# A change to a kernel

A Trainium2 kernel in Tile for eight cores. Each change is traced through the code before it is run; then its result is given, and at the end why.

## The inputs

From the reference program:

~~~python
kernel_name = 'mk_adj_ffn_d1_adj_256_b664ec'
~~~

The reference program's inputs, by name, type and shape, before any split over the cores:

~~~text
x: bfloat16 [3327, 256]
adj: bfloat16 [3327, 3327]
L0_gnn_W: bfloat16 [256, 256]
L0_gnn_We: bfloat16 [8, 1]
L0_gnn_be: bfloat16 [8]
L0_gnn_a_src: bfloat16 [8, 32]
L0_gnn_a_dst: bfloat16 [8, 32]
L0_gnn_Wr: bfloat16 [256, 256]
L0_gnn_br: bfloat16 [256]
L0_ffn_ln1_w: bfloat16 [256]
L0_ffn_ln2_w: bfloat16 [256]
L0_ffn_wq: bfloat16 [256, 256]
L0_ffn_wk: bfloat16 [128, 256]
L0_ffn_wv: bfloat16 [128, 256]
L0_ffn_wo: bfloat16 [256, 256]
L0_ffn_router_w: bfloat16 [8, 256]
L0_ffn_w1: bfloat16 [8, 682, 256]
L0_ffn_w2: bfloat16 [8, 256, 682]
L0_ffn_w3: bfloat16 [8, 682, 256]
~~~

## The kernel

This version passes the check below. Parts that the changes do not touch are left out, as marked.

~~~python
import ml_dtypes
import numpy as np
from concourse import mybir, bass
import concourse.tile as tile
F32, F16, BF16 = mybir.dt.float32, mybir.dt.float16, mybir.dt.bfloat16
U16, U32 = mybir.dt.uint16, mybir.dt.uint32
ALU = mybir.AluOpType
ACT = mybir.ActivationFunctionType
AX = mybir.AxisListType
N, NPAD, M, P, T, C = 3327, 3328, 416, 104, 4, 256
KS = 6
K1 = KS + 1
# ... lines 13 to 15 left out
CAP = 160
GROUPS = [list(range(8))]
# ... lines 18 to 22 left out
def _rope_const():
# ... lines 24 to 26 left out
    for c in range(8):
# ... lines 28 to 30 left out
        for hf in range(2):
            out[c, hf * 64:hf * 64 + 32, 0] = cs
            out[c, hf * 64 + 32:hf * 64 + 64, 0] = cs
            out[c, hf * 64:hf * 64 + 32, 1] = -sn
            out[c, hf * 64 + 32:hf * 64 + 64, 1] = sn
# ... lines 36 to 44 left out
def kernel(tc, ins, outs):
# ... lines 46 to 50 left out
    V, S, G, PE, SY = nc.vector, nc.scalar, nc.gpsimd, nc.tensor, nc.sync
# ... lines 52 to 67 left out
    from contextlib import ExitStack
    with ExitStack() as st:
# ... lines 70 to 73 left out
        xt = ct("xt", [P, T, C], BF16)
        xv = x[0:3320, :].rearrange("(m r) c -> r m c", r=8)
        SY.dma_start(out=xt[:, 0:3, :], in_=xv[bass.ds(pid, 1), 0:312, :].rearrange("o (t p) c -> (o p) t c", p=P))
        SY.dma_start(out=xt[0:103, 3, :], in_=xv[bass.ds(pid, 1), 312:415, :].rearrange("o p c -> (o p) c"))
        SY.dma_start(out=xt[103:104, 3, :], in_=x[bass.ds(lastr, 1), :])
        wn = ct("n_L0_gnn_W", [128, 2, C], BF16)
        S.dma_start(out=wn[:], in_=ins["L0_gnn_W"][:, :].rearrange("(a p) c -> p a c", p=128))
        cp = ct("cp", [128, 128 + 128 + 2 * NV + 16 + CAP], F32)
        S.dma_start(out=cp[:], in_=cpack_d[:, :])
# ... lines 83 to 87 left out
        S.dma_start(out=asd[:, 0, :], in_=ins["L0_gnn_a_dst"][:, :].flatten().rearrange("(a p) -> p a", p=128))
        S.dma_start(out=asd[:, 1, :], in_=ins["L0_gnn_a_src"][:, :].flatten().rearrange("(a p) -> p a", p=128))
        iot = ct("iot", [P, CAP], F16)
        G.tensor_copy(iot[:], cp[0:P, 272 + 2 * NV:])
        idh = ct("idh", [128, 128], F16)
# ... lines 93 to 95 left out
        idb = ct("idb", [128, 128], BF16)
        V.tensor_copy(idb[:], ident)
# ... lines 98 to 106 left out
        ones_r = ct("ones_r", [1, 128], BF16)
        V.memset(ones_r[:], 1.0)
# ... lines 109 to 123 left out
        xbase = nc.dram_tensor("xbase", [P, T * C], F32)
        x1 = ct("x1", [P, T, C], F32)
        y = ct("y", [P, T, C], F32)
        x2 = ct("x2", [P, T, C], F32)
        fl16 = ct("fl16", [P, T, C], F16)
        msk = ct("msk", [P, T, 8], BF16)
        wts = ct("wts", [P, T, 8], F32)
        hhL = ct("hhL", [128, 2, M], F16)
        hhT = ct("hhT", [128, 2, M], F16)
        wqT = ct("wqT", [128, 2, 4, 2, 64], BF16)
        wqR = ct("wqR", [128, 2, 4, 2, 64], BF16)
        wkT = ct("wkT", [128, 2, 2, 2, 64], BF16)
        wkR = ct("wkR", [128, 2, 2, 2, 64], BF16)
        wvT = ct("wvT", [128, 2, 128], BF16)
        woT = ct("woT", [128, 2, 256], BF16)
        rwT = ct("rwT", [128, 2, 8], F32)
        vaug = ct("vaug", [128, NKT, 2, 192], F16)
        kall = ct("kall", [128, 2, NKT, 8, 16], F16)
        ko = ct("ko", [128, 2, M], F16)
# ... lines 143 to 145 left out
        def rsqrt_act(dst, src, eps, tmp):
            S.activation(tmp, src, ACT.Ln, bias=eps)
            S.activation(dst, tmp, ACT.Exp, scale=-0.5)
        def route(t, yT, pl_, pp_):
            ps = pp_.tile([P, 256], F32, name="pao", tag="pao")
            for g in range(2):
                PE.matmul(ps[:], lhsT=yT[:, g, t * P:(t + 1) * P], rhs=woT[:, g, :], start=(g == 0), stop=(g == 1))
# ... lines 153 to 162 left out
            S.copy(fl16[:, t, :], fl[:])
# ... lines 164 to 170 left out
            for ck in range(2):
                PE.matmul(pl[:], lhsT=flf[:, ck, :], rhs=rwT[:, ck, :], start=(ck == 0), stop=(ck == 1))
# ... lines 173 to 180 left out
            S.activation(ex[:], lg[:], ACT.Exp, bias=sm[:, 0:1], accum_out=sm[:, 1:2])
# ... lines 182 to 186 left out
        def store(fall):
            SY.dma_start(out=out[0:2496, :].rearrange("(t p r) c -> p t (r c)", t=3, p=P), in_=fall[:, 0:3, :, :].rearrange("p t r c -> p t (r c)"))
            S.dma_start(out=out[2496:2496 + 824, :].rearrange("(p r) c -> p (r c)", r=8), in_=fall[0:103, 3, :, :].rearrange("p r c -> p (r c)"))
            S.dma_start(out=out[3320:3327, :].rearrange("(o r) c -> o r c", o=1), in_=fall[103:104, 3, 0:7, :])
        with ExitStack() as sa:
            pa = sa.enter_context(tc.tile_pool(name="pa", bufs=1))
            pk = sa.enter_context(tc.tile_pool(name="pk", bufs=2))
            pp = sa.enter_context(tc.tile_pool(name="ppA", bufs=1, space=bass.MemoryType.PSUM))
            adv = adj[0:3320, :].rearrange("(m r) c -> r m c", r=8)
            adt = [pa.tile([P, NPAD], BF16, name="adt%d" % t, tag="adt", bufs=3) for t in range(T)]
            for t in range(T):
                V.memset(adt[t][:, N:NPAD], 0.0)
            def load_adj(t):
                if t < 3:
                    SY.dma_start(out=adt[t][:, 0:N], in_=adv[bass.ds(pid, 1), t * P:(t + 1) * P, :].rearrange("o p c -> (o p) c"))
                else:
                    SY.dma_start(out=adt[t][0:103, 0:N], in_=adv[bass.ds(pid, 1), 312:415, :].rearrange("o p c -> (o p) c"))
                    SY.dma_start(out=adt[t][103:104, 0:N], in_=adj[bass.ds(lastr, 1), :])
            dmask = pa.tile([P, 8 * P], BF16, name="dmask")
            SY.dma_start(out=dmask[:], in_=dmask_d[bass.ds(pid, 1), :, :].rearrange("o p j -> (o p) j"))
            load_adj(0)
            dgb = pa.tile([P, T], BF16, name="dgb")
            dfl = adj[:, :].flatten()[0:3320 * (N + 1)].rearrange("(m r s) -> r m s", r=8, s=N + 1)
            for t in range(3):
                SY.dma_start(out=dgb[:, t:t + 1], in_=dfl[bass.ds(pid, 1), t * P:(t + 1) * P, 0:1].rearrange("o p s -> (o p) s"))
            SY.dma_start(out=dgb[0:103, 3:4], in_=dfl[bass.ds(pid, 1), 312:415, 0:1].rearrange("o p s -> (o p) s"))
            SY.dma_start(out=dgb[103:104, 3:4], in_=adj[bass.ds(lastr, 1), bass.ds(lastr, 1)])
            beb = ct("beb", [P, 8], BF16)
            SY.dma_start(out=beb[:], in_=ins["L0_gnn_be"][:].unsqueeze(0).to_broadcast([P, 8]))
            load_adj(1)
            web = ct("web", [128, 8], BF16)
            SY.dma_start(out=web[:], in_=ins["L0_gnn_We"][:, :].rearrange("h o -> o h").to_broadcast([128, 8]))
            load_adj(2)
            load_adj(3)
            def load_w(name, rows):
                t = ct("n_" + name, [128, rows // 128, C], BF16)
                SY.dma_start(out=t[:], in_=ins[name][:, :].rearrange("(a p) c -> p a c", p=128))
                return t
            wrn = load_w("L0_gnn_Wr", 256)
            brn = ct("brn", [1, 256], BF16)
            SY.dma_start(out=brn[:], in_=ins["L0_gnn_br"][:].unsqueeze(0))
            lnw = ct("lnw", [128, 2, 2], BF16)
            SY.dma_start(out=lnw[:, 0, :], in_=ins["L0_ffn_ln1_w"][:].rearrange("(a p) -> p a", p=128))
            SY.dma_start(out=lnw[:, 1, :], in_=ins["L0_ffn_ln2_w"][:].rearrange("(a p) -> p a", p=128))
            lnwf = ct("lnwf", [128, 2, 2], F32)
            G.tensor_copy(lnwf[:], lnw[:])
            wqn = load_w("L0_ffn_wq", 256)
            wkn = load_w("L0_ffn_wk", 128)
            wvn = load_w("L0_ffn_wv", 128)
            won = load_w("L0_ffn_wo", 256)
            rwn = ct("rwn", [8, C], BF16)
            SY.dma_start(out=rwn[:], in_=ins["L0_ffn_router_w"][:, :])
            wexp = []
            for wi, nm in ((0, "L0_ffn_w1"), (1, "L0_ffn_w3")):
                w = pwx.tile([128, 6, C], BF16, name="wn%d" % wi)
                SY.dma_start(out=w[:, 0:5, :], in_=ins[nm][0, 0:640, :].rearrange("(a p) c -> p a c", p=128))
                SY.dma_start(out=w[0:42, 5, :], in_=ins[nm][0, 640:682, :])
                wexp.append(w)
            w2 = pwx.tile([128, 2, HID], BF16, name="w2n")
            SY.dma_start(out=w2[:], in_=ins["L0_ffn_w2"][0, :, :].rearrange("(a p) f -> p a f", p=128))
            rope = ct("rope", [128, 2, M], F32)
            SY.dma_start(out=rope[:], in_=rope_d[bass.ds(pid, 1), :, :, :].rearrange("o p a m -> (o p) a m"))
            maskb = ct("maskb", [128, 16], BF16)
            SY.dma_start(out=maskb[:], in_=mask_d[bass.ds(pid, 1), :, :].rearrange("o p a -> (o p) a"))
            lal = ct("lal", [1, M], F32)
            SY.dma_start(out=lal[:], in_=lal_d[bass.ds(pid, 1), :])
            keys = [pa.tile([P, NPAD], U32, name="key%d" % i) for i in range(2)]
            for i in range(2):
                kv16 = keys[i][:].bitcast(U16).rearrange("p (j two) -> p j two", two=2)
                G.iota(kv16[:, :, 0].rearrange("p (m r) -> p m r", r=8), pattern=[[1, M], [M, 8]], base=0, channel_multiplier=0,
                       allow_small_or_imprecise_dtypes=True)
            def transpose_to(dst_fn, src, nchunk, rows=128):
                for a in range(nchunk):
                    for ck in range(2):
# ... lines 261 to 266 stand in the diff
                def f(ps, ck, a):
                    S.copy(dst[:, ck, :].rearrange("p (d h) -> p h d", h=8)[:, a * 4:(a + 1) * 4, :],
                           ps[:].rearrange("p (h d) -> p h d", d=32))
                return f
            def plain_dst(dst):
                def f(ps, ck, a):
                    S.copy(dst[:, ck, a * 128:(a + 1) * 128], ps[:])
                return f
            def dup_transpose(dst, rot, src, nch):
                nh = 2 * nch
                for ck in range(2):
                    ps = pp.tile([128, 2, 128], BF16, name="pdup", tag="ptr", bufs=2)
                    for a in range(nch):
                        PE.transpose(ps[:, a, :], src[:, a, ck * 128:(ck + 1) * 128], idb[:])
                    flat = ps[:, 0:nch, :].rearrange("p a f -> p (a f)")
# ... lines 282 to 291 stand in the diff
                        V.tensor_scalar(ablk[:, a, k * 8:(k + 1) * 8], hsel[:, a, :], asd[:, k, a:a + 1], None, ALU.mult)
                wsd = pa.tile([128, 2, 16], F16, name="wsd")
                for ck in range(2):
                    ps = pp.tile([128, 16], F32, name="pwsd", tag="ptr", bufs=2)
                    for a in range(2):
                        PE.matmul(ps[:], lhsT=wn[:, a, ck * 128:(ck + 1) * 128], rhs=ablk[:, a, :], start=(a == 0), stop=(a == 1))
                    V.tensor_copy(wsd[:, ck, :], ps[:])
                xnT = pa.tile([128, 2, 2, M], F16, name="xnT")
                htab = nc.dram_tensor("htab", [NPAD, 272], U16)
                hrow = pa.tile([P, T, 272], U16, name="hrow")
                pay = pa.tile([P, T, 3, 21], F32, name="pay")
                G.memset(pay[:, :, 1:3, 12:13], 0.0)
                Gts = [pa.tile([128, 2, K1, 272], U16, name="Gt%d" % i) for i in range(2)]
                for i in range(2):
                    G.memset(Gts[i][96:128, :, KS, :], 0)
                mv = pa.tile([P, T, 2], F32, name="mv")
                rs = pa.tile([P, T], F32, name="rs")
                for t in range(T):
                    bs = pk.tile([P, 6], F32, name="bs")
                    V.bn_stats(bs[:], xt[:, t, :])
                    V.bn_aggr(mv[:, t, :], bs[:])
                lt = pa.tile([P, T], F32, name="lt")
                rsqrt_act(rs[:], mv[:, :, 1], eps5[0:P, :], lt[:])
                for t in range(T):
                    xn = pk.tile([P, C], F32, name="xn")
                    V.tensor_scalar(xn[:], xt[:, t, :], mv[:, t, 0:1], rs[:, t:t + 1], ALU.subtract, ALU.mult)
                    ps = pp.tile([128, 2, P], F32, name="pxn", tag="pxn" if t % 2 == 0 else "pst")
# ... lines 319 to 321 left out
                    S.copy(hi, ps[:])
                    V.tensor_tensor(xnT[:, 1, :, t * P:(t + 1) * P], ps[:], hi, ALU.subtract)
                def xn_matmul(ps, rhs, t, start, stop):
                    for i, (hl, ck) in enumerate(((0, 0), (0, 1), (1, 0), (1, 1))):
                        PE.matmul(ps, lhsT=xnT[:, hl, ck, t * P:(t + 1) * P], rhs=rhs[:, ck, :], start=start and i == 0, stop=stop and i == 3)
                for t in range(T):
                    ph = pp.tile([P, 272], F32, name="ph", tag="ph" if t % 2 == 0 else "pn")
                    xn_matmul(ph[:, 0:256], WT, t, True, True)
                    xn_matmul(ph[:, 256:272], wsd, t, True, True)
                    S.copy(hrow[:, t, 0:256].bitcast(F16), ph[:, 0:256])
                    S.copy(hrow[:, t, 256:272].bitcast(F32), ph[:, 256:264])
                    V.tensor_tensor(pay[:, t, :, 13:21], ph[:, 264:272].unsqueeze(1).to_broadcast([P, 3, 8]),
                                    beb[0:P, :].unsqueeze(1).to_broadcast([P, 3, 8]), ALU.add)
# ... lines 335 to 339 left out
            sel = pa.tile([P, T, 3, 128], F32, name="sel")
            G.memset(sel[:, :, 1:3, 0:P], 0.0)
            G.memset(sel[:, :, 0, P:128], 0.0)
            G.tensor_copy(sel[:, :, 0, 0:P], ident[0:P, 0:P].unsqueeze(1).to_broadcast([P, T, P]))
            selb = pa.tile([P, T, 3, 128], BF16, name="selb")
            G.tensor_copy(selb[:, :, 0, :], sel[:, :, 0, :])
            G.memset(selb[:, :, 1:3, 0:P], 0.0)
            selTb = pa.tile([128, T, 2, P], BF16, name="selTb")
            NSEG = 8
            SEG = NPAD // NSEG
            B3 = [128, K1, 8]
# ... lines 351 to 370 stand in the diff
                    for jj in range(0, 6, 3):
                        ps = pp.tile([128, 3, 128], BF16, name="pwt", tag="pv", bufs=2)
                        tot = 0
                        for j in range(jj, jj + 3):
                            o, n = HCH[j]
                            PE.transpose(ps[:, j - jj, 0:n], w[0:n, j, ck * 128:(ck + 1) * 128], idb[0:n, 0:n])
                            tot += n
                        S.copy(dst[:, ck, jj * 128:jj * 128 + tot], ps[:].rearrange("p a b -> p (a b)")[:, 0:tot])
            def weights_c(pp):
                dst = wpk[:, 4 * HID:].rearrange("p (j c) -> p j c", c=C)
                for j in range(6):
                    o, n = HCH[j]
                    ps = pp.tile([128, 256], BF16, name="pw2", tag="pv", bufs=2)
# ... lines 384 to 390 stand in the diff
            ovk = pa.tile([P, T, 2], F32, name="ovk")
            G.tensor_copy(pay[:, :, 0, 12], dgb[:])
            sfin = pa.tile([P, 3, T], F32, name="sfin")
            mvs = pa.tile([P, T, 2], F32, name="mvs")
            def scan(t):
                key = keys[t % 2]
                win = adt[t][:, 8 * P * t:8 * P * (t + 1)]
                if t >= 2:
                    G.tensor_tensor(win, win, dmask[:], ALU.mult)
                else:
                    V.tensor_tensor(win, win, dmask[:], ALU.mult)
                kf = key[:].bitcast(F32)
                for q in range(4):
                    lo, hi = 2 * q * SEG, 2 * (q + 1) * SEG
                    S.copy(key[:, lo:hi].bitcast(BF16).rearrange("p (j two) -> p j two", two=2)[:, :, 1], adt[t][:, lo:hi])
                for sg in range(NSEG):
                    V.max(candk[:, t, sg * 8:(sg + 1) * 8], kf[:, sg * SEG:(sg + 1) * SEG])
                    yield
            def pick(t):
                cand, top = candk[:, t, :], topk[:, t, :, :]
                cand2 = pk.tile([P, NSEG * 8], F32, name="cand2")
                V.max(top[:, 0, :], cand)
                yield
                V.match_replace(cand2[:], top[:, 0, :], cand, -1e30)
                yield
                V.max(top[:, 1, :], cand2[:])
                yield
                ov = ovk[:, t, :]
                hi = top.rearrange("p a b -> p (a b)").bitcast(BF16)
                ovb = pk.tile([P, 2], BF16, name="ovb")
                V.tensor_scalar(ovb[:], hi[:, 2 * KS + 1:4 * KS + 2:2 * KS], 0.0, None, ALU.is_gt)
                ppos = pp.tile([P, 1], F32, name="ppos", tag="psm", bufs=2)
# ... lines 423 to 425 left out
                yield
                V.tensor_copy(ov, ovb[:])
                V.max(top[:, 2, :], cand2[:])
                yield
                tf = top.rearrange("p a b -> p (a b)")[:, 0:3 * KS]
                V.tensor_copy(pay[:, t, :, 0:KS], tf.bitcast(U16).rearrange("p (s k two) -> p s k two", two=2, k=KS)[:, :, :, 0])
                V.tensor_scalar(pay[:, t, :, KS:2 * KS], tf.bitcast(BF16).rearrange("p (s k two) -> p s k two", two=2, k=KS)[:, :, :, 1],
# ... lines 433 to 435 left out
                pv = pp.tile([128, 21], F32, name="pv", tag="psm", bufs=2)
                for i in range(3):
                    PE.matmul(pv[:], lhsT=sel[:, t, i, :], rhs=pay[:, t, i, :], start=(i == 0), stop=(i == 2))
                S.copy(selb[:, t, 1:3, P:128], sel[:, t, 1:3, P:128])
                yield
                V.tensor_scalar(nov[:, t, :], ov, -1.0, 1e30, ALU.add, ALU.mult)
                yield
                yield
                idx = pk.tile([128, KS], U32, name="idx", bufs=T)
                V.tensor_copy(idx[:], pv[:, 0:KS])
                vv = pk.tile([128, K1 + 8], F32, name="vv", bufs=T)
                S.copy(vv[:], pv[:, KS:21])
                vvs[t] = vv
                S.copy(posk[:, t:t + 1], ppos[:])
                for k in range(KS):
                    G.indirect_dma_start(out=Gts[t // 2][:, t % 2, k, :], out_offset=None, in_=htab[:, :],
                                         in_offset=bass.IndirectOffsetOnAxis(ap=idx[:, k:k + 1], axis=0))
                pst = pp.tile([128, 3, P], F32, name="pst", tag="pst")
                for i in range(3):
                    PE.matmul(pst[:, 0, :], lhsT=selb[:, t, i, :], rhs=idb[0:P, 0:P], start=(i == 0), stop=(i == 2))
                for i in range(2):
                    PE.matmul(pst[:, 1 + i, :], lhsT=selb[:, t, 1 + i, :], rhs=idb[0:P, 0:P], start=True, stop=True)
                S.copy(selTb[:, t, :, :], pst[:, 1:3, :])
                S.copy(selT[:, t, :], pst[:, 0, :])
                yield
            def logits(t):
                vv = vvs[t]
                bias = pk.tile([128, K1], F32, name="bias")
                V.tensor_scalar(bias[:], vv[:, 0:K1], 0.0, -1e30, ALU.is_le, ALU.mult)
                z = zb[:, t, :, :]
                V.tensor_tensor(z, vv[:, 0:K1].unsqueeze(2).to_broadcast(B3), web[:].unsqueeze(1).to_broadcast(B3), ALU.mult)
                yield
                V.tensor_tensor(z, z, vv[:, K1:K1 + 8].unsqueeze(1).to_broadcast(B3), ALU.add)
# ... lines 469 to 481 stand in the diff
                z2 = pk.tile(B3, F32, name="z2")
                zf = z2[:].rearrange("p k h -> p (k h)")
                V.tensor_tensor(z2[:], zb[:, t, :, :], Gt[:, :, 256:272].bitcast(F32), ALU.add)
                yield
                V.scalar_tensor_tensor(zf, zf, 0.2, zf, ALU.mult, ALU.max)
                yield
                zm = pk.tile([128, 8], BF16, name="zm")
                V.tensor_reduce(zm[:], z2[:].rearrange("p k h -> p h k"), AX.X, ALU.max)
                pmr = pp.tile([P, 2, 8], F32, name="pmr", tag="psm", bufs=2)
                for i in range(2):
                    PE.matmul(pmr[:, i, :], lhsT=selTb[:, t, i, :], rhs=zm[:], start=True, stop=True)
                yield
                yield
                mt = pk.tile([P, 8], BF16, name="mt")
                V.scalar_tensor_tensor(mt[:], pmr[:, 0, :], nov[:, t, 0:1], zm[0:P, :], ALU.add, ALU.max)
                yield
                V.scalar_tensor_tensor(mt[:], pmr[:, 1, :], nov[:, t, 1:2], mt[:], ALU.add, ALU.max)
                pmt = pp.tile([128, 8], F32, name="pmt", tag="psm", bufs=2)
                for i in range(3):
                    PE.matmul(pmt[:], lhsT=selb[:, t, i, :], rhs=mt[:], start=(i == 0), stop=(i == 2))
# ... lines 502 to 520 stand in the diff
                pn = Gws[t]
                rdn = pk.tile([P, 8], F32, name="rdn")
                V.reciprocal(rdn[:], pn[:, 256:264])
                yield
                xg = pk.tile([P, 256], F32, name="xg")
                V.tensor_tensor(xg[:].rearrange("p (d h) -> p d h", h=8), pn[:, 0:256].rearrange("p (d h) -> p d h", h=8),
                                rdn[:].unsqueeze(1).to_broadcast([P, 32, 8]), ALU.mult)
                yield
                x1v = x1[:, t, :].rearrange("p (h d) -> p d h", h=8)
                V.tensor_tensor(x1v, xg[:].rearrange("p (d h) -> p d h", h=8), x1v, ALU.add)
                yield
                bs = pk.tile([P, 6], F32, name="bs2")
                V.bn_stats(bs[:], x1[:, t, :])
                yield
                V.bn_aggr(mvs[:, t, :], bs[:])
                sc = pk.tile([P, 2], F32, name="sc")
                S.activation(sc[:, 1:2], mvs[:, t, 1:2], ACT.Ln, scale=1.0 + 1e-6, bias=eps11[0:P, :])
                S.activation(sc[:, 0:1], sc[:, 1:2], ACT.Exp, scale=-0.5)
                yield
                yield
                hh = pk.tile([P, C], F32, name="hh")
                V.tensor_scalar(hh[:], x1[:, t, :], mvs[:, t, 0:1], sc[:, 0:1], ALU.subtract, ALU.mult)
                ps = pp.tile([128, 2, P], F32, name="phh", tag="pxn")
                for ck in range(2):
                    PE.transpose(ps[:, ck, :], hh[:, ck * 128:(ck + 1) * 128], ident[0:P, 0:P])
                for ck in range(2):
                    S.activation(hhT[:, ck, t * P:(t + 1) * P], ps[:, ck, :], ACT.Copy, scale=lnwf[:, 0, ck:ck + 1])
                yield
                yield
                for ck in range(2):
# ... lines 551 to 584 stand in the diff
            G.memset(vaug[:].bitcast(U32), 0x3C003C00)
            S.activation(sfin[:, 1, :], mvs[:, :, 1], ACT.Ln, bias=eps5[0:P, :])
            S.activation(sfin[:, 0, :], sfin[:, 1, :], ACT.Exp, scale=-0.5)
            V.scalar_tensor_tensor(sfin[:, 2, :], mvs[:, :, 0], -1.0, sfin[:, 0, :], ALU.mult, ALU.mult)
            for t in range(T):
                S.activation(y[:, t, :], x1[:, t, :], ACT.Identity, bias=sfin[:, 2, t:t + 1], scale=sfin[:, 0, t:t + 1])
            for t in range(T):
                V.tensor_reduce(flg[0:P, t:t + 1], candk[:, t, :].bitcast(BF16).rearrange("p (s k two) -> p s k two", k=8, two=2)[:, :, 7, 1], AX.X, ALU.max)
                V.tensor_copy(flg[0:P, 4 + t:5 + t], topk[:, t, :, :].rearrange("p a b -> p (a b)").bitcast(BF16)[:, 6 * KS + 1:6 * KS + 2])
                V.tensor_copy(ssk[:, t, :], pay[:, t, 0, 13:21])
            V.tensor_reduce(flg[0:P, 8:12], ovk[:], AX.X, ALU.add)
            V.tensor_tensor(flg[0:P, 8:12], flg[0:P, 8:12], posk[:], ALU.add)
        sw = st.enter_context(ExitStack())
        wall = sw.enter_context(tc.tile_pool(name="pwall", bufs=1)).tile([128, 8, WPK], BF16, name="wall")
        with ExitStack() as sb:
# ... lines 600 to 602 left out
            qa = pb.tile([128, 4, M], F16, name="qa")
            vo = pq.tile([16, NKT, 128], F16, name="vo", bufs=1)
            kraw = pq.tile([128, 8, 2, M], F16, name="kraw", bufs=1)
            vall = pq.tile([128, NKT, 128], F16, name="vall", bufs=1)
            with tc.tile_pool(name="ppB1", bufs=2, space=bass.MemoryType.PSUM) as pp1:
# ... lines 608 to 621 left out
                for g in range(2):
                    proj(wkT, wkR, g, ko[:, g, :], False)
                G.memset(ko[64:65, :, :], -1.0)
                for k0 in range(0, NKT, 4):
                    kn = min(4, NKT - k0)
                    pv = pp1.tile([16, 4, 128], F32, name="pv", tag="pv")
                    for kk in range(kn):
                        for ck in range(2):
                            PE.matmul(pv[:, kk, :], lhsT=hhT[:, ck, (k0 + kk) * 16:(k0 + kk + 1) * 16], rhs=wvT[:, ck, :],
                                      start=(ck == 0), stop=(ck == 1))
                    S.copy(vo[:, k0:k0 + kn, :], pv[:, 0:kn, :])
# ... lines 633 to 644 left out
                for h in range(4):
                    proj(wqT, wqR, h, qa[:, h, :], True)
# ... lines 647 to 656 left out
                for g in range(2):
# ... lines 658 to 663 left out
                    V.scalar_tensor_tensor(lv, lv, 0.5, lal[:].unsqueeze(1).to_broadcast([1, 2, M]), ALU.mult, ALU.add)
                    S.activation(qa[64:65, 2 * g:2 * g + 2, :], lv, ACT.Exp, bias=kr[:, g:g + 1])
            engs = (V.tensor_copy, S.copy, V.tensor_copy, S.copy, V.tensor_copy, G.tensor_copy, V.tensor_copy, S.copy)
# ... lines 667 to 672 left out
            yT = pb.tile([128, 2, M], F16, name="yT")
            with tc.tile_pool(name="ppB2", bufs=3, space=bass.MemoryType.PSUM) as pp2, \
                    tc.tile_pool(name="ppB3", bufs=1, space=bass.MemoryType.PSUM) as pp3:
                def scores(kt, g, dst):
                    n = M - 16 * kt
                    for hh_ in range(2):
# ... lines 679 to 681 left out
                        PE.matmul(d[:, 0:16], lhsT=idb[:], rhs=maskb[:], start=False, stop=True)
                lds = []
                for g in range(2):
                    po = pp3.tile([128, 2, 512], F32, name="po", tag="po")
                    for a in range(NKT // 2):
# ... lines 687 to 689 left out
                        ps = pp2.tile([128, 2, 512], F32, name="ps", tag="ps")
# ... lines 691 to 693 left out
                        S.activation(pt[:], ps[:, :, 0:W2], ACT.Exp, scale=0.125)
# ... lines 695 to 703 left out
                    S.activation(rd[:], ld[:], ACT.Exp, scale=-1.0)
# ... lines 705 to 710 left out
            with tc.tile_pool(name="ppB4", bufs=2, space=bass.MemoryType.PSUM) as pp4:
                for t in range(T):
                    route(t, yT, pw, pp4)
        with ExitStack() as sc_:
            pe_ = sc_.enter_context(tc.tile_pool(name="pe", bufs=1))
            ph_ = sc_.enter_context(tc.tile_pool(name="phx", bufs=2))
            ppc = sc_.enter_context(tc.tile_pool(name="ppC", bufs=1, space=bass.MemoryType.PSUM))
            acc = pe_.tile([P, T, C], F32, name="acc")
            G.tensor_tensor(acc[:], x1[:], x2[:], ALU.add)
# ... lines 720 to 723 left out
            posm = pe_.tile([P, T, 8], F16, name="posm")
# ... lines 725 to 736 left out
            wt16 = pe_.tile([P, T, 8], F16, name="wt16")
            G.tensor_copy(wt16[:], wts[:])
            Sel = pe_.tile([P, 8, T, CAP], F16, name="Sel")
            Selw = pe_.tile([P, 8, T, 128], F16, name="Selw")
            Selx = pe_.tile([P, 2, T, 4, CAP - 128], F16, name="Selx")
            for e in range(8):
                V.tensor_tensor(Sel[:, e, :, :], posm[:, :, e:e + 1].to_broadcast([P, T, CAP]), iot[:].unsqueeze(1).to_broadcast([P, T, CAP]), ALU.is_equal)
                wv = wt16[:, :, e:e + 1]
                G.tensor_tensor(Selw[:, e, :, :], Sel[:, e, :, 0:128], wv.to_broadcast([P, T, 128]), ALU.mult)
                G.tensor_tensor(Selx[:, e // 4, :, e % 4, :], Sel[:, e, :, 128:CAP], wv.to_broadcast([P, T, CAP - 128]), ALU.mult)
# ... lines 747 to 749 left out
            def dispatch(e):
                px = ppc.tile([128, 2, CAP], F32, name="px", tag="px")
                for ck in range(2):
                    for t in range(T):
                        PE.matmul(px[:, ck, :], lhsT=fl16[:, t, ck * 128:(ck + 1) * 128], rhs=Sel[:, e, t, :], start=(t == 0), stop=(t == T - 1))
                xe = ph_.tile([128, 2, CAP], F16, name="xe")
                S.activation(xe[:, 0, :], px[:, 0, :], ACT.Copy, scale=lnwf[:, 1, 0:1])
                V.tensor_scalar(xe[:, 1, :], px[:, 1, :], lnwf[:, 1, 1:2], None, ALU.mult)
                return xe
            def combine(sw, ys, last):
                pc = ppc.tile([128, T, P], F16, name="pc", tag="px")
                for t in range(T):
                    PE.transpose(pc[:, t, :], sw(t), idh[0:P, 0:P])
                cw = ph_.tile([128, T, P], F16, name="cw")
                S.copy(cw[:], pc[:])
# ... lines 765 to 768 left out
            for e in range(8):
# ... lines 770 to 784 left out
                py = ppc.tile([128, 2, C], F32, name="py", tag="py")
# ... lines 786 to 792 left out
                S.copy(ys2[e // 4][32 * k:32 * k + 32, :], py[0:CAP - 128, 1, :])
# ... lines 794 to 798 left out
            pfl = ppc.tile([1, 2, 8], F32, name="pflag", tag="px")
# ... lines 800 to 813 left out
        with tc.If(bad > 0), ExitStack() as sf:
            with tc.tile_pool(name="pf", bufs=1) as pf, tc.tile_pool(name="ppf", bufs=1, space=bass.MemoryType.PSUM) as ppf:
# ... lines 816 to 832 left out
                def load_chunk(i, n, table):
                    V.memset(adjc[:], 0.0)
                    for t in range(3):
                        SY.dma_start(out=adjc[:, t, 0:n], in_=adv2[bass.ds(pid, 1), t * P:(t + 1) * P, bass.ds(i * 128, n)].rearrange("o p c -> (o p) c"))
                    SY.dma_start(out=adjc[0:103, 3, 0:n], in_=adv2[bass.ds(pid, 1), 312:415, bass.ds(i * 128, n)].rearrange("o p c -> (o p) c"))
                    SY.dma_start(out=adjc[103:104, 3, 0:n], in_=adj[bass.ds(lastr, 1), bass.ds(i * 128, n)])
                    for r in range(8):
                        SY.dma_start(out=sdb[:, r * 16:(r + 1) * 16, :], in_=hv[r, bass.ds(i * 16, 16), 256:272].unsqueeze(0).to_broadcast([P, 16, 16]))
                        if table:
                            SY.dma_start(out=hc[r * 16:(r + 1) * 16, :], in_=hv[r, bass.ds(i * 16, 16), :])
                    if table:
                        V.tensor_copy(hcf[:], hc[:, 0:256].bitcast(F16))
                def logits(t):
                    V.tensor_copy(ac[:].rearrange("p (r u) -> p r u", r=8), adjc[:, t, :].rearrange("p (u r) -> p r u", r=8))
                    V.tensor_scalar(ab[:], ac[:], 0.0, -1e30, ALU.is_le, ALU.mult)
                    B = [P, 128, 8]
                    V.tensor_tensor(fz[:], ac[:].unsqueeze(2).to_broadcast(B), web[0:P, :].unsqueeze(1).to_broadcast(B), ALU.mult)
                    V.tensor_tensor(fz[:], fz[:], sdb[:].bitcast(F32), ALU.add)
                    V.tensor_tensor(fz[:], fz[:], ssk[:, t, :].unsqueeze(1).to_broadcast(B), ALU.add)
                    zf = fz[:].rearrange("p q h -> p (q h)")
                    V.scalar_tensor_tensor(zf, zf, 0.2, zf, ALU.mult, ALU.max)
                    V.tensor_tensor(fz[:], fz[:], ab[:].unsqueeze(2).to_broadcast(B), ALU.add)
                def chunk_max(i, n):
                    load_chunk(i, n, False)
                    for t in range(T):
                        logits(t)
                        V.tensor_reduce(fr[:], fz[:].rearrange("p q h -> p h q"), AX.X, ALU.max)
                        V.tensor_tensor(fmax[:, t, :], fmax[:, t, :], fr[:], ALU.max)
                def chunk_sum(i, n):
                    load_chunk(i, n, True)
                    for t in range(T):
                        logits(t)
                        V.tensor_tensor(fz[:], fz[:], fmax[:, t, :].unsqueeze(1).to_broadcast([P, 128, 8]), ALU.subtract)
                        S.activation(fz[:], fz[:], ACT.Exp)
# ... lines 867 to 884 left out
                SY.dma_start(out=x1[:].rearrange("p t c -> p (t c)"), in_=xbase[:, :])
                for t in range(T):
                    fa = fagg[:, t, :].rearrange("p (h d) -> p h d", h=8)
                    V.tensor_tensor(fa, fa, fden[:, t, :].unsqueeze(2).to_broadcast([P, 8, 32]), ALU.mult)
                    V.tensor_tensor(x1[:, t, :], x1[:, t, :], fagg[:, t, :], ALU.add)
                    bs = pf.tile([P, 6], F32, name="fbs")
                    V.bn_stats(bs[:], x1[:, t, :])
# ... lines 892 to 895 left out
                    V.tensor_scalar(y[:, t, :], x1[:, t, :], m2[:, 0:1], sc[:, 0:1], ALU.subtract, ALU.mult)
# ... lines 897 to 908 left out
            qa = pg.tile([128, 4, M], F16, name="fqa")
            with tc.tile_pool(name="pf2", bufs=1) as pf, tc.tile_pool(name="ppf2", bufs=1, space=bass.MemoryType.PSUM) as ppf:
                vo = pf.tile([16, NKT, 128], F16, name="fvo")
                kraw = pf.tile([128, 8, 2, M], F16, name="fkraw")
                vall = pf.tile([128, NKT, 128], F16, name="fvall")
# ... lines 914 to 927 left out
                for g in range(2):
                    fproj(wkT, wkR, g, ko[:, g, :], False)
                G.memset(ko[64:65, :, :], -1.0)
                for kt in range(NKT):
                    pv = ppf.tile([16, 128], F32, name="fpv", tag="fpv")
                    for ck in range(2):
                        PE.matmul(pv[:], lhsT=hhT[:, ck, kt * 16:(kt + 1) * 16], rhs=wvT[:, ck, :], start=(ck == 0), stop=(ck == 1))
                    S.copy(vo[:, kt, :], pv[:])
# ... lines 936 to 942 left out
                for h in range(4):
                    fproj(wqT, wqR, h, qa[:, h, :], True)
# ... lines 945 to 948 left out
            yT = pg.tile([128, 2, M], F16, name="fyT")
            with tc.tile_pool(name="pf3", bufs=2) as pf, tc.tile_pool(name="ppf3", bufs=2, space=bass.MemoryType.PSUM) as ppf, \
                    tc.tile_pool(name="ppf4", bufs=1, space=bass.MemoryType.PSUM) as ppg:
                mb = pf.tile([128, 2, M], BF16, name="fmb", bufs=1)
                def fscores(kt, g):
                    ps = ppf.tile([128, 2, 512], F32, name="fs", tag="fs")
                    for hh_ in range(2):
                        d = ps[:, hh_, 0:M - 16 * kt]
                        PE.matmul(d, lhsT=kall[:, g, kt, :, :].rearrange("p r u -> p (r u)"), rhs=qa[:, 2 * g + hh_, 16 * kt:M], start=True, stop=False)
                        PE.matmul(d[:, 0:16], lhsT=idb[:], rhs=maskb[:], start=False, stop=True)
                    return ps, M - 16 * kt
                for g in range(2):
# ... lines 961 to 967 left out
                    for hh_ in range(2):
                        for t in range(T):
                            PE.transpose(pt[:, hh_ * 4 + t, :], mb[:, hh_, t * P:(t + 1) * P], idb[:])
# ... lines 971 to 973 left out
                    V.tensor_tensor(dg[:], idb[0:P, 0:P].unsqueeze(1).to_broadcast([P, 8, P]), mx[:].unsqueeze(2).to_broadcast([P, 8, P]), ALU.mult)
                    pn = ppf.tile([128, 2, 512], F32, name="fpn", tag="fs")
                    for hh_ in range(2):
                        PE.matmul(pn[0:1, hh_, 0:M], lhsT=ones_c[0:P, :], rhs=dg[:, 4 * hh_:4 * hh_ + 4, :], start=True, stop=True)
                    V.tensor_copy(qa[64:65, 2 * g:2 * g + 2, :], pn[0:1, :, 0:M])
                    po = ppg.tile([128, 2, 512], F32, name="fpo", tag="fpo")
                    for kt in range(NKT):
                        ps, n = fscores(kt, g)
                        pt2 = pf.tile([128, 2, M], F16, name="fpt2")
                        S.activation(pt2[:, :, 0:n], ps[:, :, 0:n], ACT.Exp, scale=0.125)
# ... lines 984 to 989 left out
                    S.activation(rd[:], rd[:], ACT.Exp, scale=-1.0)
                    V.tensor_tensor(yT[0:64, g, :], po[0:64, 0, 0:M], rd[0:64, :], ALU.mult)
                    V.tensor_tensor(yT[64:128, g, :], po[64:128, 1, 0:M], rd[64:128, :], ALU.mult)
            with tc.tile_pool(name="pf5", bufs=1) as pf, tc.tile_pool(name="ppf5", bufs=1, space=bass.MemoryType.PSUM) as ppf:
                for t in range(T):
                    route(t, yT, pf, ppf)
        with tc.If(badx > 0):
            with tc.tile_pool(name="pf6", bufs=1) as pf, tc.tile_pool(name="ppf6", bufs=2, space=bass.MemoryType.PSUM) as ppf:
                flT = pf.tile([128, 2, M], F16, name="fflT")
                for t in range(T):
                    for ck in range(2):
                        ps = ppf.tile([128, P], F16, name="fft", tag="fpy")
# ... lines 1002 to 1031 left out
~~~

## The check

Each version is built for the chip and then run in the instruction-level simulator with its race detector on. The run must end, and the outputs must be finite and agree with the reference within bounds. A version can fail by a data race, a semaphore race, a deadlock, NaN or inf, wrong values, a read of memory that it has not written, or a refusal by the build. The simulator fills memory that was never written with NaN and refuses most reads of bytes that still belong to an earlier tile. Tile gives a tile its slot at its first write; tiles of one tag take their slots in the order in which the code first writes them, while other ready work may be reordered; a deadlock over slots is found when the kernel is built.

## Change 1, to the kernel above

~~~diff
--- before.py
+++ after.py
@@ -261,6 +261,7 @@
                         ps = pp.tile([128, 128], BF16, name="ptr", tag="ptr", bufs=2)
                         PE.transpose(ps[:, 0:rows], src[0:rows, a, ck * 128:(ck + 1) * 128], idb[0:rows, 0:rows])
                         dst_fn(ps, ck, a)
+                        yield
             WT = pa.tile([128, 2, 256], BF16, name="WT")
             WrT = pa.tile([128, 2, 256], BF16, name="WrT")
             def perm_dst(dst):
@@ -282,10 +283,11 @@
                     S.copy(dst[:, ck, :, :, :], flat.rearrange("p (h d) -> p h d", h=nh).unsqueeze(2).to_broadcast([128, nh, 2, 64]))
                     pv = flat.rearrange("p (h two d) -> p h two d", two=2, d=32)
                     for hf in range(2):
-                        (S.copy if hf else V.tensor_copy)(
-                            rot[:, ck, :, :, hf * 32:hf * 32 + 32], pv[:, :, 1 - hf, :].unsqueeze(2).to_broadcast([128, nh, 2, 32]))
+                        S.copy(rot[:, ck, :, :, hf * 32:hf * 32 + 32], pv[:, :, 1 - hf, :].unsqueeze(2).to_broadcast([128, nh, 2, 32]))
+                    yield
             with tc.high_priority():
-                transpose_to(perm_dst(WT), wn, 2)
+                for _ in transpose_to(perm_dst(WT), wn, 2):
+                    pass
                 ablk = pa.tile([128, 2, 16], BF16, name="ablk")
                 for a in range(2):
                     for k in range(2):
@@ -351,20 +353,27 @@
             selT = pa.tile([128, T, P], F16, name="selT")
             zb = pa.tile([128, T, K1, 8], F32, name="zb")
             nov = pa.tile([P, T, 2], F32, name="nov")
-            def weights_a():
-                transpose_to(perm_dst(WrT), wrn, 2)
-                dup_transpose(wqT, wqR, wqn, 2)
-                dup_transpose(wkT, wkR, wkn, 1)
-            def weights_b():
-                transpose_to(plain_dst(wvT), wvn, 1)
-                transpose_to(plain_dst(woT), won, 2)
+            def weights():
+                yield from transpose_to(perm_dst(WrT), wrn, 2)
+                brp = pa.tile([1, 256], BF16, name="brp")
+                S.copy(brp[:].rearrange("p (d h) -> p h d", h=8), brn[:].rearrange("p (h d) -> p h d", d=32))
+                for u in range(T):
+                    px = pp.tile([P, 256], F32, name="px", tag="ph")
+                    PE.matmul(px[:], lhsT=idb[0:P, 0:P], rhs=xt[:, u, :].rearrange("p (h d) -> p d h", h=8), start=True, stop=False)
+                    xn_matmul(px[:], WrT, u, False, False)
+                    PE.matmul(px[:], lhsT=ones_r[:, 0:P], rhs=brp[:], start=False, stop=True)
+                    S.copy(x1[:, u, :].rearrange("p (h d) -> p d h", h=8), px[:].rearrange("p (d h) -> p d h", h=8))
+                    yield
+                SY.dma_start(out=xbase[:, :], in_=x1[:].rearrange("p t c -> p (t c)"))
+                yield from dup_transpose(wkT, wkR, wkn, 1)
+                yield from transpose_to(plain_dst(wvT), wvn, 1)
+                yield from dup_transpose(wqT, wqR, wqn, 2)
+                yield from transpose_to(plain_dst(woT), won, 2)
                 for ck in range(2):
                     ps = pp.tile([128, 8], BF16, name="prw", tag="ptr", bufs=2)
                     PE.transpose(ps[:], rwn[:, ck * 128:(ck + 1) * 128], idb[0:8, 0:8])
-                    V.tensor_copy(rwT[:, ck, :], ps[:])
-                brp = pa.tile([1, 256], BF16, name="brp")
-                V.tensor_copy(brp[:].rearrange("p (d h) -> p h d", h=8), brn[:].rearrange("p (h d) -> p h d", d=32))
-                brp_[0] = brp
+                    S.copy(rwT[:, ck, :], ps[:])
+                    yield
             def expert_in(wi, w, pp):
                 dst = wpk[:, wi * 2 * HID:(wi + 1) * 2 * HID].rearrange("p (k f) -> p k f", k=2)
                 for ck in range(2):
@@ -384,7 +393,7 @@
                     for a in range(2):
                         PE.transpose(ps[0:n, a * 128:(a + 1) * 128], w2[:, a, o:o + n], idb[:])
                     S.copy(dst[0:n, j, :], ps[0:n, :])
-            brp_, vvs = [None], {}
+            vvs = {}
             candk = pa.tile([P, T, NSEG * 8], F32, name="candk")
             topk = pa.tile([P, T, 3, 8], F32, name="topk")
             posk = pa.tile([P, T], F32, name="posk")
@@ -469,13 +478,6 @@
                 yield
                 V.tensor_tensor(z, z, bias[:].unsqueeze(2).to_broadcast(B3), ALU.add)
                 yield
-            def residual():
-                for u in range(T):
-                    px = pp.tile([P, 256], F32, name="px", tag="ph")
-                    PE.matmul(px[:], lhsT=idb[0:P, 0:P], rhs=xt[:, u, :].rearrange("p (h d) -> p d h", h=8), start=True, stop=False)
-                    xn_matmul(px[:], WrT, u, False, False)
-                    PE.matmul(px[:], lhsT=ones_r[:, 0:P], rhs=brp_[0][:], start=False, stop=True)
-                    S.copy(x1[:, u, :].rearrange("p (h d) -> p d h", h=8), px[:].rearrange("p (d h) -> p d h", h=8))
             Gws = {}
             def combine_a(t):
                 Gt = Gts[t // 2][:, t % 2, :, :]
@@ -502,19 +504,17 @@
                 yield
                 yield
                 V.tensor_tensor(z2[:], z2[:], pmt[:].unsqueeze(1).to_broadcast(B3), ALU.subtract)
-                ze = pk.tile(B3, F16, name="ze")
-                S.activation(ze[:], z2[:], ACT.Exp)
-                yield
-                yield
-                Gw = pk.tile([128, K1, 256], F16, name="Gw")
-                V.tensor_tensor(Gw[:].rearrange("p k (d h) -> p k d h", h=8),
+                Gw = pk.tile([128, K1, 264], F16, name="Gw")
+                ze = Gw[:, :, 256:264]
+                S.activation(ze, z2[:], ACT.Exp)
+                yield
+                yield
+                V.tensor_tensor(Gw[:, :, 0:256].rearrange("p k (d h) -> p k d h", h=8),
                                 Gt[:, :, 0:256].bitcast(F16).rearrange("p k (d h) -> p k d h", h=8),
-                                ze[:].unsqueeze(2).to_broadcast([128, K1, 32, 8]), ALU.mult)
-                pn = pp.tile([P, 264], F32, name="pn", tag="pn")
+                                ze.unsqueeze(2).to_broadcast([128, K1, 32, 8]), ALU.mult)
+                pn = pp.tile([P, 264], F32, name="pn", tag="pn" if t % 2 == 0 else "ph")
                 for k in range(K1):
-                    PE.matmul(pn[:, 256:264], lhsT=selT[:, t, :], rhs=ze[:, k, :], start=(k == 0), stop=(k == KS))
-                for k in range(K1):
-                    PE.matmul(pn[:, 0:256], lhsT=selT[:, t, :], rhs=Gw[:, k, :], start=(k == 0), stop=(k == KS))
+                    PE.matmul(pn[:], lhsT=selT[:, t, :], rhs=Gw[:, k, :], start=(k == 0), stop=(k == KS))
                 Gws[t] = pn
                 yield
             def combine_b(t):
@@ -551,34 +551,33 @@
                     V.scalar_tensor_tensor(hhL[:, ck, t * P:(t + 1) * P], ps[:, ck, :], lnwf[:, 0, ck:ck + 1], hhT[:, ck, t * P:(t + 1) * P],
                                            ALU.mult, ALU.subtract)
                     yield
-            def drain(*gens):
-                gens = list(gens)
+            def drain(*gens, bg=()):
+                gens, bg = list(gens), list(bg)
                 while gens:
-                    for g in list(gens):
+                    for g in gens + bg:
                         try:
                             next(g)
                         except StopIteration:
-                            gens.remove(g)
+                            (gens if g in gens else bg).remove(g)
             def chain(*gens):
                 for g in gens:
                     yield from g
             for i in range(2):
                 S.copy(Gts[i][0:P, :, KS, :], hrow[:, 2 * i:2 * i + 2, :])
-            weights_a()
-            weights_b()
-            residual()
-            SY.dma_start(out=xbase[:, :], in_=x1[:].rearrange("p t c -> p (t c)"))
-            with tc.manual_schedule(engines={mybir.EngineType.DVE}):
+            with tc.manual_schedule(engines={mybir.EngineType.DVE, mybir.EngineType.PE}):
+                wg = weights()
                 with tc.high_priority():
                     drain(scan(0))
                     drain(pick(0), scan(1))
-                    drain(pick(1), scan(2))
-                    drain(pick(2), scan(3))
-                    drain(pick(3), chain(logits(0), logits(1), logits(2), combine_a(0)))
-                drain(chain(logits(3), combine_b(0)), combine_a(1))
-                drain(combine_a(2), combine_b(1))
-                drain(combine_a(3), combine_b(2))
-                drain(combine_b(3))
+                    drain(pick(1), scan(2), bg=[wg])
+                    drain(pick(2), scan(3), bg=[wg])
+                    drain(pick(3), chain(logits(0), combine_a(0)), bg=[wg])
+                    drain(chain(logits(1), combine_a(1)), logits(2), bg=[wg])
+                    drain(combine_a(2), combine_b(0), bg=[wg])
+                drain(wg)
+                drain(logits(3))
+                drain(combine_a(3), combine_b(1))
+                drain(combine_b(2), combine_b(3))
             G.tensor_copy(wpk[0:1, 4 * HID:4 * HID + 1], Gts[1][0:1, 1, KS - 1, 0:1])
             G.memset(wpk[:, 2 * HID * 2:], 0.0)
             G.tensor_copy(vaug[0:1, 0, 0, 0:1], Gts[1][0:1, 1, KS - 1, 0:1])
~~~

### Trace

1. The diff, hunk by hunk.
 - `transpose_to` and `dup_transpose` gain a `yield`. The rotated copy is always `S.copy`. The `WT` call is exhausted by `for _ in ...: pass`.
 - `weights_a`, `weights_b` and `residual` merge into the generator `weights()`, which uses PSUM tags `ptr` and `ph` and writes `x1`, `xbase` and `brp`.
 - `brp_` goes.
 - `combine_a`: `ze` becomes columns 256:264 of `Gw`, now `[128, K1, 264]`; `pn` takes tag `pn` for even t and `ph` for odd t; one matmul group of 264 columns replaces two.
 - `drain` gains `bg`. The manual schedule covers DVE and PE, and the drain sequence changes, ending in `drain(combine_b(2), combine_b(3))`.

2. Generators. Does any call to `transpose_to` run without being iterated? The printed calls are the `WT` loop and the `yield from` lines, so each body runs. In `drain`, `(gens if g in gens else bg).remove(g)` removes by identity. A finished `wg` passed again raises StopIteration once and leaves the new list. `drain(wg)` finishes any rest. This closes.

3. `weights()` against its readers. Steps: 4 for `WrT`, 4 for `px`, then 2 + 2 + 2 + 4 + 2, which is 16 + 4 = 20 before the end. Does `x1` exist before `combine_b(0)` adds to it? The first drain with `bg` holds `scan(2)`, which yields 8 times, so it runs at least 9 rounds. Step 8 writes the last `px` and its `S.copy` into `x1`. `combine_b(0)` comes four drains later. `brp` is written by `S.copy` ahead of its matmul, inside the same generator. Closed by the round count.

4. Tag `ph`, one slot. Its writers in code order are `ph` for t = 0 and 2, `px` for u = 0..3, `pn(1)`, `pn(3)`. Could a `px` follow `pn(1)` and wait for `combine_b(1)`? By step 3 all four `px` are out during `drain(pick(1), scan(2), bg=[wg])`, before `combine_a(1)`. `pn(3)` waits for `pn(1)`: its readers in `combine_b(1)` are `V.reciprocal(rdn[:], pn[:, 256:264])` in round 1 and the `xg` multiply in round 2, while `combine_a(3)` writes `pn` many yields later. For tag `pn`, `pn(2)` waits on `combine_b(0)` in the same way, with reads in rounds 1 and 2 of the joint drain. No cycle here.

5. Tag `psm`, two slots. In `drain(pick(3), chain(logits(0), combine_a(0)), ...)` the pick can hold `ppos` and `pv` when `pmr` asks for a slot. `logits(0)` takes 3 rounds, so `pmr` is in round 6, about when `pv` is written. Can PE stand at `pmr` for ever? The printed last reader of `ppos` is `S.copy(posk[:, t:t + 1], ppos[:])` on ScalarE, which is not under the manual schedule and depends only on `ppos` there. `mt` on DVE waits for `pmr`, yet nothing printed makes that copy wait for `mt`. Lines 423 to 425 and 433 to 435 are left out; the printed lines give no cycle.

6. The widened `Gw`. Who writes columns 256:264? `S.activation(ze, z2[:], ACT.Exp)`, with 8 columns for each of K1 = 7. The DVE product writes 0:256. The matmul reads 264 columns, all written. The output is 264 fp32 = 1056 bytes, inside one 2 KiB bank, and a single group opens with `start=(k == 0)`, as the Trainium skill's PSUM page asks for the first matmul of a group. SBUF: 7 × 8 × 2 bytes move from `ze` into `Gw`, with no growth. The `S.copy` reads of BF16 PSUM are legal, since ScalarE reads PSUM in any dtype.

7. Tag `pxn`, the last drain. `ps = pp.tile([128, 2, P], F32, name="phh", tag="pxn")` names no `bufs`, and `pp` is `ppA` with `bufs=1`, so there is one slot. The printed tags agree: `pxn`, `pst`, `ph`, `pn` at one bank each and `ptr`, `psm` at two each make 8, the PSUM bank count. In earlier drains only one `combine_b` runs at a time. Now `combine_b(2)` and `combine_b(3)` start together and advance one yield each per round. Does the single slot survive that?

8. The rounds by hand. Let r be the round in which `hh` is formed; both generators have the same yields, so r is the same for both.
 - Round r, t = 2: DVE `hh(2)`, PE transposes into `phh(2)`, ScalarE `hhT` copies. Then t = 3: DVE `hh(3)`, PE transposes into `phh(3)`.
 - Round r+1: neither issues anything (two bare yields in a row).
 - Round r+2: DVE `scalar_tensor_tensor` on `phh(2)`, ck = 0; the `yield` stands inside `for ck in range(2)`; then DVE on `phh(3)`, ck = 0.
 - Round r+3: DVE on `phh(2)`, ck = 1; then on `phh(3)`, ck = 1.
 The DVE order is therefore stt(2,0), stt(3,0), stt(2,1), stt(3,1).

9. Following the slot. `phh(3)` gets its slot at its first PE write, which needs `phh(2)` released. The release needs every reader of `phh(2)`, and stt(2,1) is one. DVE is under `tc.manual_schedule`, which holds DVE to the written order, so stt(2,1) stands behind stt(3,0). stt(3,0) reads `phh(3)`, which PE cannot write before the release. The cycle is stt(3,0) → transposes of `phh(3)` → release of `phh(2)` → stt(2,1) → stt(3,0). Could another engine break it? Both stt instructions are on VectorE, whose queue the Trainium skill describes as strict FIFO, and the other readers of `phh(2)`, the ScalarE copies, do not free the slot alone. It does not close.

10. Weighing. The psum-slot questions on `ph`, `pn` and `psm` close on printed lines, and the data path of `Gw` is sound. The cycle on `pxn` holds on every schedule that respects the written DVE order, and it arises at slot allocation, before any value is computed. The forecast is a deadlock over the slot of tag `pxn`, found while the kernel is built, between `combine_b(2)` and `combine_b(3)`.

Verdict before the run: it deadlocks (chance of passing: 4 in 100).

### Result

The version deadlocked.

~~~text
concourse.bass_interp.DeadlockException: Deadlock detected!
Tile phh_979 (needed by I-980, InstMatmult from kernel.py::545) is waiting for a slot of tag 'pxn' of pool 'ppA' (bufs=1); all of that tag's slots are held by phh_972.
If the tiles on a line above must be live at the same time, raise bufs= for their tag or give some of them another tag.
Core 0, ins I-981, InstMatmult from kernel.py::545 deadlocked waiting for instruction I-980, InstMatmult from kernel.py::545 to start in instruction I-981
Core 0, ins I-982, InstActivation from kernel.py::547 deadlocked waiting for instruction I-980, InstMatmult from kernel.py::545 to complete in instruction I-982
Core 0, ins I-982, InstActivation from kernel.py::547 deadlocked waiting for instruction I-981, InstMatmult from kernel.py::545 to complete in instruction I-982
Core 0, ins I-983, InstActivation from kernel.py::547 deadlocked waiting for instruction I-982, InstActivation from kernel.py::547 to start in instruction I-983
Core 0, ins I-985, InstTensorScalarPtr from kernel.py::551 deadlocked waiting for instruction I-982, InstActivation from kernel.py::547 to complete in instruction I-985
Core 0, ins I-985, InstTensorScalarPtr from kernel.py::551 deadlocked waiting for instruction I-983, InstActivation from kernel.py::547 to complete in instruction I-985
Core 0, ins I-986, InstTensorScalarPtr from kernel.py::551 deadlocked waiting for instruction I-985, InstTensorScalarPtr from kernel.py::551 to start in instruction I-986
Core 0, ins I-987, InstTensorScalarPtr from kernel.py::551 deadlocked wai
~~~

## Trying a fix

Step 9 found this cycle: `phh_979` is the `phh` of `combine_b(3)`, and `phh_972` that of `combine_b(2)` holds the one slot of `pxn`. The joint last drain set it off; a second slot must come from a tag idle by then, `pst`, since all eight banks are taken.

~~~diff
--- before.py
+++ after.py
@@ -541,5 +541,5 @@
                 hh = pk.tile([P, C], F32, name="hh")
                 V.tensor_scalar(hh[:], x1[:, t, :], mvs[:, t, 0:1], sc[:, 0:1], ALU.subtract, ALU.mult)
-                ps = pp.tile([128, 2, P], F32, name="phh", tag="pxn")
+                ps = pp.tile([128, 2, P], F32, name="phh", tag="pxn" if t % 2 == 0 else "pst")
                 for ck in range(2):
                     PE.transpose(ps[:, ck, :], hh[:, ck * 128:(ck + 1) * 128], ident[0:P, 0:P])
~~~

With `phh(2)` on `pxn` and `phh(3)` on `pst`, the alternating DVE reads no longer need one slot twice. Both tags stay at one bank, and 832 bytes fit below the 1248 of `pst`. The last `pick` tile is read only by ScalarE copies before `phh(1)` comes, and `phh(1)` is read out before the last drain. The `pk` tiles of the two generators fit `bufs=2`. A left-out line or a hidden later fault remains the risk; passing is likely. Chance of passing: 88 in 100.

The patched version passed the check.

The run confirms that the patch cures the cycle. It adds no order to the last drain and keeps the change whole; `phh(1)` now waits for the `pst` tile of `pick(3)`, and `phh(3)` for `phh(1)`. By the code, two drains in sequence would also free the one slot in time, at the price of the joint drain; that was not run. The patched version was not run on a chip.

## Why change 1 failed

The deciding rule, from the code and the message: under a fixed engine order, two tiles can share one slot only if every use of the first on that engine stands before the first instruction there that waits for the second. The kernel before the change held the same `tag="pxn"` line, protected by `drain(combine_a(3), combine_b(2))` followed by `drain(combine_b(3))`: one `combine_b` at a time.

On a chip. The build stops while the instructions are being ordered, so no program exists and nothing reaches a chip.

The trace in hindsight. The forecast was right, by the real cause. Steps 8 and 9 decided it: the round-by-round DVE order, then the slot release that stands behind it. Step 7 found the single slot and the first joint `combine_b` pair. Recounted, these hold: 20 yields in `weights()`, the last `px` in its eighth step, at least 9 rounds with `scan(2)`, 1056 bytes for `pn`, 8 PSUM banks by the printed tags.

Step 5 rested partly on left-out lines, and said so. The patched version differs from the failing one only in the `phh` tag, so its pass settles the doubts on `ph`, `pn`, `psm` and the wider `Gw` for this check.

To carry over. When a change interleaves two generators that used to run one after the other under a fixed engine order, write out that order for both, and check, for each tag with more tiles than slots, that a tile's last use on that engine comes before the first instruction there that waits for the tile that takes over its slot.
